# A change to a kernel

A Trainium2 kernel in Tile for eight cores. Each change is traced through the code before it is run; then its result is given, and at the end why.

## The reference

~~~python
import numpy as np
import jax
import jax.numpy as jnp
def _softmax(x, axis=-1):
    return jax.nn.softmax(x, axis=axis)
def _gelu(x):
    return jax.nn.gelu(x, approximate=True)
def _silu(x):
    return jax.nn.silu(x)
def _sigmoid(x):
    return jax.nn.sigmoid(x)
def _layernorm(x, axis=-1, eps=1e-05):
    m = jnp.mean(x, axis=axis, keepdims=True)
    v = jnp.var(x, axis=axis, keepdims=True)
    return (x - m) / jnp.sqrt(v + eps)
def _scatter_add(tgt, idx, src, axis=0):
    return tgt.at[idx].add(src)
def _segment_sum(src, seg, n):
    return jax.ops.segment_sum(src, seg, n)
kernel_name = 'mk_adj_preln_d2_adj_r2_2010b6'
def setup_float32(seed: int=0):
    np.random.seed(seed)
    _w = jnp.asarray
    def _rec_inputs():
        import jax
        import jax.numpy as jnp
        _gk = jax.random.key(0)
        x = -0.000929 + 1 * jax.random.normal(jax.random.fold_in(_gk, 1), (8192, 64), jnp.float32)
        _a = jax.random.bernoulli(jax.random.fold_in(_gk, 2), 0.000244141, (8192, 8192))
        _a = jnp.logical_or(_a, jnp.swapaxes(_a, -1, -2))
        _a = jnp.logical_or(_a, jnp.eye(8192, dtype=bool))
        _af = _a.astype(jnp.float32)
        _af = _af * jax.random.uniform(jax.random.fold_in(_gk, 3), (8192, 8192), jnp.float32, 0.05, 1)
        adj = _af
        return (x, adj)
    x, adj = _rec_inputs()
    def _L0_gnn_setup():
        import jax, jax.numpy as jnp
        import numpy as np
        P_DROP = 0.1
        key = jax.random.key(0)
        k1, k2, k3 = jax.random.split(key, 3)
        N, D = (8192, 64)
        x = jax.random.normal(k1, (N, D), dtype=jnp.float32)
        adj = jax.random.uniform(k2, (N, N), dtype=jnp.float32)
        u = jax.random.uniform(k3, (N, D), dtype=jnp.float32)
        return {'x': x, 'adj': adj, 'u': u}
    _L0_gnn_all = _L0_gnn_setup()
    _L0_gnn_in = {k: v for k, v in _L0_gnn_all.items() if k in ('u',)}
    del _L0_gnn_all
    def _L1_gnn_setup():
        import jax, jax.numpy as jnp
        import numpy as np
        N = 8192
        F_IN = 64
        F_OUT = 64
        key = jax.random.key(0)
        k1, k2, k3 = jax.random.split(key, 3)
        inp = jax.random.normal(k1, (N, F_IN), dtype=jnp.float32)
        adj = jax.random.uniform(k2, (N, N), dtype=jnp.float32)
        limit = np.sqrt(6.0 / (F_IN + F_OUT)).astype(np.float32)
        W = jax.random.uniform(k3, (F_IN, F_OUT), dtype=jnp.float32, minval=-limit, maxval=limit)
        b = jnp.zeros((F_OUT,), dtype=jnp.float32)
        return {'input': inp, 'adj': adj, 'W': W, 'b': b}
    _L1_gnn_all = _L1_gnn_setup()
    _L1_gnn_in = {k: v for k, v in _L1_gnn_all.items() if k in ('W', 'b')}
    del _L1_gnn_all
    return {'x': x, 'adj': adj, 'L0_gnn_u': _L0_gnn_in['u'], 'L1_gnn_W': _L1_gnn_in['W'], 'L1_gnn_b': _L1_gnn_in['b']}
def reference_float32(x, adj, L0_gnn_u, L1_gnn_W, L1_gnn_b):
    import jax
    import jax.numpy as jnp
    def _L0_gnn_ref(x, adj, u):
        import jax, jax.numpy as jnp
        import numpy as np
        P_DROP = 0.1
        keep = (u >= P_DROP).astype(x.dtype)
        x_drop = x * keep / (1.0 - P_DROP)
        return jnp.matmul(adj, x_drop)
    def _L1_gnn_ref(input, adj, W, b):
        import jax, jax.numpy as jnp
        import numpy as np
        N = 8192
        F_IN = 64
        F_OUT = 64
        h = input @ W
        out = adj @ h + b
        return out
    h = jnp.maximum(_layernorm(x, axis=-1), 0.0)
    x = x + _L0_gnn_ref(h, adj, L0_gnn_u)
    h = jnp.maximum(_layernorm(x, axis=-1), 0.0)
    x = x + _L1_gnn_ref(h, adj, L1_gnn_W, L1_gnn_b)
    return x
_drawn_inputs = setup_float32
def setup_float32(seed=0):
    import zlib
    import numpy as np
    out = dict(_drawn_inputs(seed))
    spreads = {'L1_gnn_b': (0.0, 0.1)}
    factors = {}
    for name, (base, spread) in spreads.items():
        noise = np.random.default_rng([zlib.crc32(name.encode()), seed]).standard_normal(out[name].shape)
        drawn = base * np.exp(spread * noise) if base else spread * noise
        out[name] = jnp.asarray(drawn.astype(out[name].dtype))
    for name, factor in factors.items():
        out[name] = (out[name] * factor).astype(out[name].dtype)
    return out
def setup_inputs():
    return {k: jnp.asarray(v).astype(jnp.bfloat16) for k, v in setup_float32(0).items()}
def reference(**inputs):
    out = reference_float32(**{k: v.astype(jnp.float32) for k, v in inputs.items()})
    return jax.tree.map(lambda v: v.astype(jnp.bfloat16), out)
~~~

## The kernel

This version passes the check below.

~~~python
from concourse import mybir
F32 = mybir.dt.float32
BF16 = mybir.dt.bfloat16
ALU = mybir.AluOpType
AX = mybir.AxisListType
ACTF = mybir.ActivationFunctionType
ALL = [list(range(8))]
def input_shard_spec():
    return {}
PIECES = ((0, 1), (1, 2), (3, 1), (4, 2), (6, 2))
LAST = ((0, 1), (1, 3), (4, 2), (6, 2))
def plan():
    MM, HALF, FLIP = 34, 3200, 602
    flips, t, free = {}, 2700, 9300
    for c in range(8):
        t += 2900 if c == 1 else 364 if c > 1 else 0
        for R0, n in ((0, 4), (4, 4)) if c < 7 else LAST:
            t += HALF * n // 4
            free = max(free + (1450 if R0 == 0 and 0 < c < 7 else 0), t + 1100)
            for R in range(R0, R0 + n):
                free += FLIP
                flips[c, R] = free
    last = t
    cuts = lambda c: [(R, 1) for R in range(8)] if c > 5 else ((0, 4), (4, 2), (6, 1), (7, 1))
    ready = {("l1", c, R0, n): max(14300, flips[c, R0 + n - 1] + 180) for c in range(8) for R0, n in cuts(c)}
    for R in range(LAST[1][0], 8):
        del ready["l1", 7, R, 1]
    ready["begin", 7] = flips[6, 5]
    cost = lambda op: {"l1": op[-1] * 8 * MM, "l2": 4 * MM}.get(op[0], 0 if op[0] == "turn" else 140)
    rank = lambda op: (0,) if op[0] in ("turn", "project", "begin") else (1, op[1], op[2]) if op[0] == "l1" else (2, op[2], op[1], op[3]) if op[2] < 6 else (2, 6 + sum(c + n <= op[1] for c, n in PIECES[3:]), op[2], op[1], op[3])
    now, order = 0, []
    while ready:
        able = [op for op in ready if ready[op] <= now]
        if not able:
            now = min(ready.values())
            continue
        op = min(able, key=rank)
        del ready[op]
        order.append(op)
        now += cost(op)
        if op == ("turn", 6):
            for R in range(LAST[1][0], 8):
                ready["l1", 7, R, 1] = max(now, flips[7, R] + (180 if R < 7 else -200))
        if op[0] == "l1" and op[2] + op[3] == 8:
            ready["turn", op[1]] = now + (1000 if op[1] != 6 else 700)
            ready["project", op[1]] = now + (1150 if op[1] != 6 else 2200)
        elif op[0] == "project":
            j = op[1]
            sent = now + 700
            seen = sent + (1100 + min(3600 if j < 5 else 1300, last - sent) if sent < last else 700)
            for i in range(8):
                for h in range(2):
                    ready["l2", i, j, h] = max(seen, flips[i, 4 * h + 3] + 180)
    return order
def kernel(tc, ins, outs):
    import concourse.bass as bass
    from concourse.libnrt import PhysicalAddress
    from concourse.masks import make_identity
    from concourse.replica_groups import get_dma_mask_from_physical, logical_to_physical_core_id
    nc = tc.nc
    x, adj, u = ins["x"], ins["adj"], ins["L0_gnn_u"]
    W, b = ins["L1_gnn_W"], ins["L1_gnn_b"]
    out = outs[0]
    D, E1 = 64, 65
    with (
        tc.sbuf_pool(name="const", bufs=1) as const,
        tc.sbuf_pool(name="nat", bufs=3) as natp,
        tc.sbuf_pool(name="tail", bufs=1) as tailp,
        tc.sbuf_pool(name="work", bufs=2) as work,
        tc.sbuf_pool(name="once", bufs=1) as once,
        tc.psum_pool(name="pl", bufs=2) as pl,
        tc.psum_pool(name="pa", bufs=1) as pap,
    ):
        xs = const.tile([128, 8, D], BF16, name="xs")
        us = const.tile([128, 8, D], BF16, name="us")
        bs = const.tile([128, D], BF16, name="bs")
        identb = const.tile([128, 128], BF16, name="identb")
        adjT = [const.tile([128, 8, 4, 256], BF16, name=f"adjT{c}") for c in range(8)]
        h1m = const.tile([128, 8 * E1], BF16, name="h1m")
        h1a = const.tile([128, 8, 8 * E1], BF16, name="h1a")
        x7 = const.tile([128, E1], BF16, name="x7")
        g2m = [const.tile([128, D], BF16, name=f"g2m{c}") for c in range(8)]
        g2a = [const.tile([128, 8, D], BF16, name=f"g2a{c}") for c in range(8)]
        om = [const.tile([128, n * D], BF16, name=f"om{c}") for c, n in PIECES]
        oa = [const.tile([128, 8, 4 * D], BF16, name=f"oa{g}") for g in range(2)]
        x1 = const.tile([128, 8, D], F32, name="x1")
        eps81 = const.tile([128, 1], F32, name="eps81")
        warm = const.tile([128, 1], F32, name="warm")
        ws4 = const.tile([128, 2, D], BF16, name="ws4")
        mhalf = const.tile([128, 1], F32, name="mhalf")
        eps = const.tile([128, 1], F32, name="eps")
        acc2 = [pap.tile([128, n, D], F32, name=f"acc2{c}") for c, n in PIECES]
        pg = pap.tile([128, D], F32, name="pg")
        piece = [(g, i) for g, (c, n) in enumerate(PIECES) for i in range(n)]
        with tc.collective(
            replica_groups=ALL, shared_outs=[h1a[:]] + [g[:] for g in g2a] + [o[:] for o in oa], sems=12
        ) as cc:
            sems = list(cc.sems)
            def send(dst, src, k):
                cc.remote_dma_broadcast_einops(dst[:], src[:], remote_sem=sems[k], repeat="R p f -> S p R f")
            pid = nc.partition_id()
            nc.gpsimd.memset(eps[:], 1e-5)
            nc.gpsimd.memset(eps81[:], 0.81e-5)
            nc.gpsimd.memset(mhalf[:], -0.5)
            make_identity(nc, identb[:])
            def alloc(c, h):
                if c < 7:
                    return [(4 * h, 4, natp.tile([128, 4, 1024], BF16, name="nat"))]
                return [(R, n, tailp.tile([128, 4, 256 * n], BF16, name=f"tail{R}")) for R, n in (LAST[:2], LAST[2:])[h]]
            rows = adj[:, :].rearrange("(s R i c) (a j) -> c a R i s j", s=4, R=8, i=32, c=8, a=4)
            def load(c, tiles, order=(0, 2, 1, 3), engine=nc.sync):
                for R, n, nat in tiles:
                    for a in order:
                        lo = 256 * R
                        engine.dma_start(out=nat[32 * a:32 * a + 32], in_=rows[c, a, bass.ds(pid, 1), :, :, lo:lo + 256 * n].rearrange("R i s j -> (R i) s j"))
            def flip(c, tiles, then=None):
                tf = adjT[c][:].rearrange("p R t i -> p (R t i)").bitcast(F32).rearrange("p (R t s i) -> p R t s i", R=8, t=4, s=4)
                for R0, n, nat in tiles:
                    natf = nat[:].bitcast(F32).rearrange("p s (R j t) -> p R t s j", R=n, t=4)
                    for R in range(n):
                        nc.vector.transpose(out=tf[:, R0 + R], in_=natf[:, R])
                        if R == 0 and then is not None:
                            then()
            def l1(c, acc, R0, n):
                for R in range(R0, R0 + n):
                    for cj in range(8):
                        t, r = cj // 2, cj % 2
                        lhsT = adjT[c][:, R, t, :].rearrange("p (i r) -> p r i", r=2)[:, r, :]
                        nc.tensor.matmul(acc, lhsT, h1a[:, R, cj * E1:cj * E1 + acc.shape[-1]], start=False, stop=(R == 7 and cj == 7))
            started = [False] * len(PIECES)
            def l2(i, j, h):
                t, r = j // 2, j % 2
                g, k = piece[i]
                for R in range(4 * h, 4 * h + 4):
                    lhsT = adjT[i][:, R, t, :].rearrange("p (i r) -> p r i", r=2)[:, r, :]
                    nc.tensor.matmul(acc2[g][:, k, :], lhsT, g2a[j][:, R, :], start=not started[g], stop=(j == 7 and R == 7), skip_group_check=True)
                    started[g] = True
            def h1():
                st = work.tile([128, 8, 6], F32, name="st8")
                mv = work.tile([128, 8, 2], F32, name="mv8")
                rs = work.tile([128, 8], F32, name="rs8")
                sx = work.tile([128, 8], F32, name="sx")
                xc = once.tile([128, 8, D], F32, name="xc")
                hm = h1m[:].rearrange("p (c d) -> p c d", d=E1)
                keep = once.tile([128, 8, D], BF16, name="keep")
                nc.gpsimd.tensor_scalar(out=keep[:], in0=us[:], scalar1=0.1, scalar2=None, op0=ALU.is_ge)
                for k in range(2):
                    nc.gpsimd.dma_start(out=ws4[:, k, :], in_=W[None, 32 * k:32 * k + 32, :].to_broadcast([4, 32, D]))
                nc.gpsimd.dma_start(out=bs[:], in_=b[None, :].to_broadcast([128, D]))
                for c in range(8):
                    nc.vector.bn_stats(out=st[:, c, :], in_=xs[:, c, :])
                for c in range(8):
                    nc.vector.bn_aggr(out=mv[:, c, :], in_=st[:, c, :])
                nc.scalar.activation(rs[:], mv[:, :, 1], ACTF.Sqrt, scale=0.81, bias=eps81[:])
                nc.vector.tensor_tensor(out=xc[:], in0=xs[:], in1=mv[:, :, 0:1].to_broadcast([128, 8, D]), op=ALU.subtract)
                nc.vector.scalar_tensor_tensor(out=xc[:], in0=xc[:], scalar=0.0, in1=keep[:], op0=ALU.max, op1=ALU.mult)
                nc.vector.reciprocal(rs[:], rs[:])
                for c in range(3):
                    nc.scalar.activation(hm[:, c, 0:D], xc[:, c, :], ACTF.Copy, scale=rs[:, c:c + 1], accum_out=sx[:, c:c + 1])
                nc.vector.tensor_tensor(out=hm[:, 3:8, 0:D], in0=xc[:, 3:8, :], in1=rs[:, 3:8].unsqueeze(2).to_broadcast([128, 5, D]), op=ALU.mult)
                nc.vector.tensor_reduce(out=sx[:, 3:8], in_=hm[:, 3:8, 0:D], axis=AX.X, op=ALU.add)
                nc.gpsimd.tensor_scalar(out=hm[:, :, D], in0=sx[:], scalar1=-1.0 / D, scalar2=None, op0=ALU.mult)
                return mv
            def send_h1():
                send(h1a, h1m, 0)
                cc.wait_inc(sems[0], 16, acquire=[h1a[:]])
            def ln(c, acc):
                hc = work.tile([128, D], BF16, name="hc")
                rs = work.tile([128, 1], F32, name="rs")
                if c == 6:
                    sm = work.tile([128, 1], F32, name="sm")
                    sq = work.tile([128, D], F32, name="sq")
                    v = work.tile([128, 1], F32, name="v")
                    nc.scalar.activation(x1[:, c, :], acc[:, 0:D], ACTF.Copy, accum_out=sm[:])
                    nc.gpsimd.tensor_scalar(out=sm[:], in0=sm[:], scalar1=-1.0 / D, scalar2=None, op0=ALU.mult)
                    nc.scalar.activation(hc[:], acc[:, 0:D], ACTF.Relu, bias=sm[:])
                    nc.scalar.activation(sq[:], acc[:, 0:D], ACTF.Square, bias=sm[:], accum_out=v[:])
                    nc.gpsimd.tensor_scalar(out=v[:], in0=v[:], scalar1=1.0 / D, scalar2=1e-5, op0=ALU.mult, op1=ALU.add)
                    nc.gpsimd.tensor_tensor(out=rs[:], in0=v[:], in1=mhalf[:], op=ALU.pow)
                    return hc, rs
                st = work.tile([128, 6], F32, name="st")
                mv = work.tile([128, 2], F32, name="mv")
                if c < 7:
                    nm = work.tile([128, 1], F32, name="nm")
                    sc = work.tile([128, D], F32, name="sc")
                    nc.vector.tensor_scalar(out=sc[:], in0=acc, scalar1=-1.0 / D, scalar2=None, op0=ALU.mult, op1=ALU.add, accum_out=nm[:])
                    nc.vector.bn_stats(out=st[:], in_=acc)
                    nc.vector.tensor_scalar(out=hc[:], in0=acc, scalar1=nm[:], scalar2=0.0, op0=ALU.add, op1=ALU.max)
                    nc.vector.bn_aggr(out=mv[:], in_=st[:])
                else:
                    nc.vector.tensor_scalar(out=hc[:], in0=acc[:, 0:D], scalar1=acc[:, D:E1], scalar2=0.0, op0=ALU.add, op1=ALU.max)
                    nc.vector.bn_stats(out=st[:], in_=acc[:, 0:D])
                    hTs[c] = turn(hc)
                    nc.vector.bn_aggr(out=mv[:], in_=st[:])
                nc.scalar.activation(rs[:], mv[:, 1:2], ACTF.Sqrt, bias=eps[:])
                return hc, rs
            def turn(hc):
                hT = work.tile([128, 2, 32], BF16, name="hT")
                nc.vector.transpose(out=hT[:], in_=hc[:].rearrange("p (k d) -> p k d", k=2))
                return hT
            def project(c, acc, hT, rs):
                for q in range(4):
                    lo = slice(32 * q, 32 * q + 32)
                    for k in range(2):
                        nc.tensor.matmul(pg[lo, :], hT[lo, k, :], ws4[lo, k, :], start=(k == 0), stop=(k == 1), tile_position=(32 * q, 32 * q))
                nc.scalar.mul(g2m[c][:], pg[:], rs[:])
                send(g2a[c], g2m[c], 1 + c)
                cc.wait_inc(sems[1 + c], 16, acquire=[g2a[c][:]])
                if c != 6:
                    nc.scalar.copy(x1[:, c, :], acc[:, 0:D])
                nc.gpsimd.tensor_tensor(out=x1[:, c, :], in0=x1[:, c, :], in1=bs[:], op=ALU.add)
            E = mybir.EngineType
            with tc.manual_schedule(engines={E.PE, E.DVE, E.Activation, E.Pool, E.SP}):
                halves = [(c, h) for c in range(8) for h in range(2)]
                nats = [[] for _ in range(8)]
                def take():
                    if halves:
                        c, h = halves.pop(0)
                        tiles = alloc(c, h)
                        nats[c] += tiles
                        return c, tiles
                late = []
                def fetch():
                    if (p := take()):
                        c, tiles = p
                        if c < 7:
                            load(*p)
                        elif not late:
                            load(c, tiles[:1])
                            late.append((tiles[1:], (0, 2, 1, 3), nc.sync))
                        else:
                            late.append((tiles, (0, 2, 1, 3), nc.sync))
                def fetch_late():
                    nat = late[0][0][0][2]
                    nc.scalar.copy(nat[:, 0, 0:2], identb[:, 0:2])
                    for part in late:
                        load(7, *part)
                first = take()
                load(*first, order=(0,))
                rows8 = lambda t, p: t[:, :].rearrange("(s R i c) d -> R s i (c d)", s=4, R=8, c=8)[bass.ds(p, 1)].rearrange("R s i f -> (R s) i f")
                nc.sync.dma_start(out=xs[:].rearrange("p c d -> p (c d)"), in_=rows8(x, pid))
                nc.scalar.dma_start(out=us[:].rearrange("p c d -> p (c d)"), in_=rows8(u, pid))
                load(*first, order=(2, 1, 3))
                fetch()
                nc.scalar.activation(warm[:], eps[:], ACTF.Sqrt)
                mx = h1()
                gate = take()
                load(*gate, order=(0,))
                nc.gpsimd.memset(gate[1][0][2][64:96, 0, 0:2], 0.0)
                send_h1()
                load(*gate, order=(2, 1, 3))
                nc.gpsimd.tensor_copy(out=x7[:, 0:D], in_=xs[:, 7, :])
                nc.gpsimd.tensor_scalar(out=x7[:, D:E1], in0=mx[:, 7, 0:1], scalar1=-1.0, scalar2=None, op0=ALU.mult)
                accs, hcs, hTs = {}, {}, {}
                flipped = [0] * 8
                def flip_next(c, then=None):
                    R, n, nat = nats[c].pop(0)
                    flip(c, [(R, n, nat)], then)
                    flipped[c] = R + n
                    fetch()
                def begin(c):
                    accs[c] = pl.tile([128, E1], F32, name="acc")[:, 0:D if c < 7 else E1]
                    nc.tensor.matmul(accs[c], identb[:], xs[:, c, :] if c < 7 else x7[:], start=True, stop=False)
                for op in plan():
                    kind, c = op[0], op[1]
                    if kind == "l1":
                        R0, n = op[2:]
                        if R0 == 0 and c < 7:
                            begin(c)
                        while flipped[c] < R0 + n:
                            flip_next(c)
                        l1(c, accs[c], R0, n)
                        if R0 + n == 8:
                            hcs[c] = ln(c, accs[c])
                    elif kind == "begin":
                        begin(c)
                    elif kind == "turn":
                        hc, rs = hcs[c]
                        if c == 6:
                            if flipped[7] == 0:
                                flip_next(7)
                            flip_next(7, lambda: hTs.update({6: turn(hc)}))
                        else:
                            if c < 7:
                                hTs[c] = turn(hc)
                            invert = lambda: nc.vector.reciprocal(rs[:], rs[:])
                            if c < 6:
                                flip_next(c + 1, invert)
                            else:
                                invert()
                    elif kind == "project":
                        project(c, accs[c], hTs[c], hcs[c][1])
                        if c == 5:
                            fetch_late()
                    else:
                        l2(*op[1:])
                        g, k = piece[c]
                        first, n = PIECES[g]
                        if op[2:] == (7, 1) and k == n - 1:
                            nc.vector.tensor_tensor(out=om[g][:].rearrange("p (c d) -> p c d", d=D), in0=acc2[g][:], in1=x1[:, first:first + n, :], op=ALU.add)
                for arm in tc.SwitchCoreId([E.Pool], n=128):
                    base = arm.logical - arm.logical % 8
                    chip = [logical_to_physical_core_id(base + r, arm.node_id_4) for r in range(8)]
                    to = PhysicalAddress.from_phys(chip[0])
                    masks = [get_dma_mask_from_physical(p, chip[0]) for p in chip]
                    me = arm.logical % 8
                    for g, (first, n) in enumerate(PIECES):
                        half, lo = first // 4, first % 4 * D
                        if first == 3:
                            send(oa[half][:, :, lo:lo + n * D], om[g], 11)
                        else:
                            cc.remote_dma(oa[half][:, me, lo:lo + n * D], om[g][:], remote_sem=sems[9 + half], pid=to.pnc, routing_id=to.rid, dma_engine_mask=masks[me])
                    if me == 0:
                        for half in range(2):
                            cc.wait_inc(sems[9 + half], 2 * sum(m.bit_count() for m in masks), acquire=[oa[half][:]])
                cc.wait_inc(sems[11], 16, acquire=[oa[0][:]])
                ov = out[:, :].rearrange("(s R i g c) d -> g s i R (c d)", s=4, R=8, g=2, c=4)
                with tc.If(pid == 0):
                    for g in range(2):
                        for a in range(4):
                            (nc.sync if a % 2 == 0 else nc.scalar).dma_start(out=ov[g, a], in_=oa[g][32 * a:32 * a + 32])
~~~

## The check

Each version is built for the chip and then run in the instruction-level simulator with its race detector on. The run must end, and the outputs must be finite and agree with the reference within bounds. A version can fail by a data race, a semaphore race, a deadlock, NaN or inf, wrong values, a read of memory that it has not written, or a refusal by the build. The simulator fills memory that was never written with NaN and refuses most reads of bytes that still belong to an earlier tile. Tile gives a tile its slot at its first write; tiles of one tag take their slots in the order in which the code first writes them, while other ready work may be reordered; a deadlock over slots is found when the kernel is built.

## Change 1, to the kernel above

~~~diff
--- before.py
+++ after.py
@@ -43,7 +43,7 @@
                 ready["l1", 7, R, 1] = max(now, flips[7, R] + (180 if R < 7 else -200))
         if op[0] == "l1" and op[2] + op[3] == 8:
             ready["turn", op[1]] = now + (1000 if op[1] != 6 else 700)
-            ready["project", op[1]] = now + (1150 if op[1] != 6 else 2200)
+            ready["project", op[1]] = now + (1150 if op[1] < 6 else 2200 if op[1] == 6 else 850)
         elif op[0] == "project":
             j = op[1]
             sent = now + 700
@@ -188,10 +188,10 @@
                     nc.vector.tensor_scalar(out=hc[:], in0=acc, scalar1=nm[:], scalar2=0.0, op0=ALU.add, op1=ALU.max)
                     nc.vector.bn_aggr(out=mv[:], in_=st[:])
                 else:
+                    nc.vector.bn_stats(out=st[:], in_=acc[:, 0:D])
                     nc.vector.tensor_scalar(out=hc[:], in0=acc[:, 0:D], scalar1=acc[:, D:E1], scalar2=0.0, op0=ALU.add, op1=ALU.max)
-                    nc.vector.bn_stats(out=st[:], in_=acc[:, 0:D])
+                    nc.vector.bn_aggr(out=mv[:], in_=st[:])
                     hTs[c] = turn(hc)
-                    nc.vector.bn_aggr(out=mv[:], in_=st[:])
                 nc.scalar.activation(rs[:], mv[:, 1:2], ACTF.Sqrt, bias=eps[:])
                 return hc, rs
             def turn(hc):
~~~

### Trace

1. The hunks, in order.
 - In `plan()`, the ready time of `("project", 7)` falls from `now + 1150` to `now + 850`. For c < 6 it stays 1150, and for c = 6 it stays 2200. This touches only the emission order.
 - In `ln`, branch c = 7, `bn_stats` moves before the `hc` `tensor_scalar`, and `bn_aggr` moves before `hTs[c] = turn(hc)`. It touches `acc` (pool `pl`), `st`, `mv`, `hc` and `hT`. No shape, tag or semaphore changes.

2. The `ln` hunk. `bn_stats` reads `acc[:, 0:D]` and writes `st`. The `tensor_scalar` reads `acc` and writes `hc`. Neither depends on the other, so the swap keeps the values. `bn_aggr` still follows `bn_stats`, and `turn(hc)` still follows the write of `hc`. The one tensor input from PSUM is `acc[:, 0:D]`; `acc[:, D:E1]` is a pointer scalar, which the Trainium skill (PSUM page) does not count against the limit of one PSUM tensor input. Tags `st`, `mv`, `hc` and `hT` have 2 bufs and are each written once here, with readers emitted afterwards. This closes.

3. The `plan()` hunk. Let T be `now` after `("l1", 7, 7, 1)`. The turn is still set by `ready["turn", op[1]] = now + (1000 if op[1] != 6 else 700)`, hence T+1000. The project is now at T+850, where before it was T+1150. Question: can the project be popped before the turn? `able` holds only ops with `ready[op] <= now`. If both were able, `min` would take the turn, inserted first in the dict with the same rank `(0,)`. So the order hangs on whether `now` ever falls in [T+850, T+1000).

4. Which costs can remain after T? An `l1` of one R costs 8·34 = 272, which could jump the window. `l1` for 7 with R ≥ 1 enters only at `("turn", 6)`, and R = 7 has the latest flip: `flips[7,7] - 200` is 402 above `flips[7,6]`, against +180 for R = 6. Lower c and lower R rank first and have earlier flips, so every other `l1` is done by T. "begin" for 7 is ready at `flips[6, 5]` with rank 0, also earlier.

5. Could project 6 (cost 140, earlier in the dict) be popped inside the window, then let the turn catch up? Let T6 be the end of `l1` for 6. Turn 6 comes at T6+700 or later. Seven `l1` ops of 272 follow, so the last one starts no earlier than T6+700+6·272 = T6+2332. Project 6 is ready at T6+2200 with rank 0, so it is popped before that. Projects 0 to 5 are earlier still. After T only `l2` (4·34 = 136), turn 7 and project 7 remain.

6. Run by hand from T with `l2` work present: T+136, 272, 408, 544, 680, 816, 952. At 816 neither is able; at 952 project 7 is able and turn 7 (1000) is not. With idle time, `now = min(ready.values())` cannot pass T+850 without stopping there. In general a step of 136 from below T+850 ends below T+986. So `("project", 7)` precedes `("turn", 7)` with certainty.

7. What does the turn do for c = 7? The transpose is already in `ln`, so `hTs[7]` exists and there is no KeyError. The turn runs only `invert()`, which is `nc.vector.reciprocal(rs[:], rs[:])`. `ln` leaves `rs` as `ACTF.Sqrt` of the variance plus eps. `project` then emits `nc.scalar.mul(g2m[c][:], pg[:], rs[:])` before any reciprocal. Dependencies follow emission order: the mul reads the square root, and the later reciprocal waits for that read. This is neither a race nor a cycle. `g2m[7]` is pg·std in place of pg/std, and that is broadcast to `g2a[7]`.

8. Is the error large enough? The factor is the row variance of x1. x has variance near 1; the diagonal term and about four neighbours add to it, giving roughly 2. Every row in block c = 7 carries its own diagonal weight of 0.05 to 1 into `l2(7, 7, h)`, and rows elsewhere have neighbours in it. h@W is of order 0.7 per element, so errors of several tenths arise in many outputs, far above bf16 rounding. All values are finite.

9. The `l2` ops for j = 7. Flips run at 602 each from 9300, so they end near 56500, well past `last` = 33384; `seen` is thus `sent + 700` for both 6 and 7. Project 6 is earlier, so j = 6 stays ready first, and (7, 1) with k = n-1 stays last in each piece. `started` and the final add into `om` are intact. Semaphore 8 for `g2a[7]` is still incremented and waited on once per core. This closes.

10. Forecast: the `ln` reorder is harmless, but the new ready time puts project 7 ahead of the turn that inverts `rs`. The build and run should end cleanly, with block 7 scaled by the deviation rather than its inverse. Finite wrong values are expected on every schedule.

Verdict before the run: it gives wrong values (chance of passing: 3 in 100).

### Result

The version gave wrong values.

~~~text
AssertionError: relative error 2.278206e-01 > 2e-2
assert 0.22782061647028293 < 0.02
~~~

## Trying a fix

Steps 6 and 7 found it: turn 7 at T+1000 follows project 7 at T+850, so the relative error 0.2278 against 2e-2 comes from `rs` still uninverted. A repair can emit that turn no later than the project; moving its ready time keeps the earlier project.

~~~diff
--- before.py
+++ after.py
@@ -43,5 +43,5 @@
                 ready["l1", 7, R, 1] = max(now, flips[7, R] + (180 if R < 7 else -200))
         if op[0] == "l1" and op[2] + op[3] == 8:
-            ready["turn", op[1]] = now + (1000 if op[1] != 6 else 700)
+            ready["turn", op[1]] = now + (1000 if op[1] < 6 else 700)
             ready["project", op[1]] = now + (1150 if op[1] < 6 else 2200 if op[1] == 6 else 850)
         elif op[0] == "project":
~~~

Turn 7 becomes able at T+700 and project 7 at T+850; if both are able, equal rank and earlier insertion still pick the turn. The reciprocal is then emitted before `nc.scalar.mul` reads `rs`. The turn costs 0 and adds no transpose or tile for c = 7, so later times, slots and semaphore counts stay. A fault hidden by the wrong values, such as a race in the tail, is the small remaining risk. Chance of passing: 95 in 100.

The patched version passed the check.

The pass confirms that the reciprocal is now emitted before the mul that reads `rs`; the patched version was not run on a chip. The patch cures the fault and gives up nothing of the change: project 7 stays at `now + 850`. Moving the reciprocal of c = 7 out of the turn into `project`, before the mul, would also do; so a repair need not move the turn, only have the reciprocal emitted before the mul. The `ln` hunk was not tested alone.

## Why change 1 failed

Dependencies follow emission order, and `plan()` sets that order from ready times, costs and ranks: it knows of no data edge between the turn and the project of one c. In the starting kernel c = 7 was protected by 1000 before 1150. A late reciprocal only waits for the mul's read, so no race is reported. A chip would be harmed too (not run): the program itself is ordered to compute the wrong scale.

The trace in hindsight. The forecast of the trace was right, and steps 6 and 7 decided it.

Step 9 is false in "`last` = 33384". Each c adds 6400 in all (3200 twice, or for c = 7 the four parts of `LAST`), so `last` is 2700 + 2900 + 6·364 + 8·6400 = 58984. Its "they end near 56500" is false as well: the floor `t + 1100` lifts the last flips to 60084 + 2·602 = 61288. Its conclusion survives: the `l1` of c = 6 ends no earlier than 55728 + 180 + 272 = 56180, so project 6 has `sent` of at least 56180 + 2200 + 140 + 700 = 59220, still past `last`.

The result settles step 8's question of size; its variance near 2 was an estimate. The patched version passed with both hunks of the change in place, which bears out the trace's reading that the `ln` reorder is harmless beside the new ready time.

To carry over. When a ready time in a planner that fixes emission order is moved, list what each operation still does for that index, here the reciprocal left in the turn of c = 7, and check that the producer is still popped before its reader.
